# Rescheduling of the head 0 expert weighting on the Vector engine, and the last-expert correction moved from GpSimd to the Scalar engine

A Trainium2 kernel in raw Bass, reviewed for correctness before it was run.

## The reference

~~~python
import numpy as np
import jax
import jax.numpy as jnp
def _softmax(x, axis=-1):
    return jax.nn.softmax(x, axis=axis)
def _gelu(x):
    return jax.nn.gelu(x, approximate=True)
def _silu(x):
    return jax.nn.silu(x)
def _sigmoid(x):
    return jax.nn.sigmoid(x)
def _layernorm(x, axis=-1, eps=1e-05):
    m = jnp.mean(x, axis=axis, keepdims=True)
    v = jnp.var(x, axis=axis, keepdims=True)
    return (x - m) / jnp.sqrt(v + eps)
def _scatter_add(tgt, idx, src, axis=0):
    return tgt.at[idx].add(src)
def _segment_sum(src, seg, n):
    return jax.ops.segment_sum(src, seg, n)
kernel_name = 'mk_sandwich_d1_jaxref_r4_bcf184'
def setup_inputs(seed: int=0):
    np.random.seed(seed)
    _w = jnp.asarray
    def _L0_attn_setup():
        import jax, jax.numpy as jnp
        import numpy as np
        EPS = 1e-06
        CHUNK = 128
        def elu_plus_one(x):
            return jax.nn.elu(x) + 1.0
        def causal_linear_attention(q, k, v):
            B, S, D = q.shape
            sq = elu_plus_one(q)
            sk = elu_plus_one(k)
            N = S // CHUNK
            sq_c = sq.reshape(B, N, CHUNK, D).transpose(1, 0, 2, 3)
            sk_c = sk.reshape(B, N, CHUNK, D).transpose(1, 0, 2, 3)
            v_c = v.reshape(B, N, CHUNK, D).transpose(1, 0, 2, 3)
            mask = jnp.tril(jnp.ones((CHUNK, CHUNK), dtype=q.dtype))
            def step(carry, inp):
                S_kv, z = carry
                sqi, ski, vi = inp
                A = jnp.einsum('bid,bjd->bij', sqi, ski) * mask
                num = jnp.einsum('bij,bje->bie', A, vi) + jnp.einsum('bid,bde->bie', sqi, S_kv)
                den = A.sum(-1) + jnp.einsum('bid,bd->bi', sqi, z)
                out = num / jnp.clip(den, EPS, None)[..., None]
                S_kv = S_kv + jnp.einsum('bcd,bce->bde', ski, vi)
                z = z + ski.sum(axis=1)
                return ((S_kv, z), out)
            init = (jnp.zeros((B, D, D), q.dtype), jnp.zeros((B, D), q.dtype))
            _, outs = jax.lax.scan(step, init, (sq_c, sk_c, v_c))
            return outs.transpose(1, 0, 2, 3).reshape(B, S, D)
        key = jax.random.key(seed)
        ks = jax.random.split(key, 8)
        B, S, D = (2, 512, 256)
        scale = 1.0 / np.sqrt(D)
        return {'hidden_states': jax.random.normal(ks[0], (B, S, D), jnp.float32), 'w_q': jax.random.normal(ks[1], (D, D), jnp.float32) * scale, 'w_k': jax.random.normal(ks[2], (D, D), jnp.float32) * scale, 'w_v': jax.random.normal(ks[3], (D, D), jnp.float32) * scale, 'w_o': jax.random.normal(ks[4], (D, D), jnp.float32) * scale, 'gate': jnp.zeros((1,), jnp.float32), 'memory': jax.random.uniform(ks[5], (D, D), jnp.float32) * 0.01, 'memory_norm': jax.random.uniform(ks[6], (D,), jnp.float32)}
    _L0_attn_in = _L0_attn_setup()
    def _L0_ffn_setup():
        import jax, jax.numpy as jnp
        import numpy as np
        B, T, H = (2, 512, 256)
        I = 1024
        HEADS = 4
        RET = 128
        NUM_EXPERTS = 1024
        NUM_KEYS = 64
        K = 8
        key = jax.random.key(seed)
        ks = jax.random.split(key, 7)
        return {'hidden_states': jax.random.normal(ks[0], (B, T, H), jnp.float32), 'W_up': jax.random.normal(ks[1], (I, H), jnp.float32) * 0.02, 'W_down': jax.random.normal(ks[2], (H, I), jnp.float32) * 0.02, 'W_q': jax.random.normal(ks[3], (HEADS * RET, H), jnp.float32) * 0.02, 'keys': jax.random.normal(ks[4], (HEADS, NUM_KEYS, 2, RET // 2), jnp.float32) * 0.02, 'down_embed': jax.random.normal(ks[5], (NUM_EXPERTS, H), jnp.float32) * 0.02, 'up_embed': jax.random.normal(ks[6], (NUM_EXPERTS, H), jnp.float32) * 0.02}
    _L0_ffn_in = _L0_ffn_setup()
    _d = {'L0_attn_hidden_states': _L0_attn_in['hidden_states'], 'L0_attn_w_q': _L0_attn_in['w_q'], 'L0_attn_w_k': _L0_attn_in['w_k'], 'L0_attn_w_v': _L0_attn_in['w_v'], 'L0_attn_w_o': _L0_attn_in['w_o'], 'L0_attn_gate': _L0_attn_in['gate'], 'L0_attn_memory': _L0_attn_in['memory'], 'L0_attn_memory_norm': _L0_attn_in['memory_norm'], 'L0_ffn_W_up': _L0_ffn_in['W_up'], 'L0_ffn_W_down': _L0_ffn_in['W_down'], 'L0_ffn_W_q': _L0_ffn_in['W_q'], 'L0_ffn_keys': _L0_ffn_in['keys'], 'L0_ffn_down_embed': _L0_ffn_in['down_embed'], 'L0_ffn_up_embed': _L0_ffn_in['up_embed']}
    _x0 = _d['L0_attn_hidden_states']
    _d['L0_attn_hidden_states'] = jax.random.normal(jax.random.fold_in(jax.random.key(seed), 1), (8, 2048, 256), dtype=_x0.dtype)
    del _x0
    return _d
def reference(L0_attn_hidden_states, L0_attn_w_q, L0_attn_w_k, L0_attn_w_v, L0_attn_w_o, L0_attn_gate, L0_attn_memory, L0_attn_memory_norm, L0_ffn_W_up, L0_ffn_W_down, L0_ffn_W_q, L0_ffn_keys, L0_ffn_down_embed, L0_ffn_up_embed):
    def _L0_attn_ref(hidden_states, w_q, w_k, w_v, w_o, gate, memory, memory_norm):
        import jax, jax.numpy as jnp
        import numpy as np
        EPS = 1e-06
        CHUNK = 128
        def elu_plus_one(x):
            return jax.nn.elu(x) + 1.0
        def causal_linear_attention(q, k, v):
            B, S, D = q.shape
            sq = elu_plus_one(q)
            sk = elu_plus_one(k)
            N = S // CHUNK
            sq_c = sq.reshape(B, N, CHUNK, D).transpose(1, 0, 2, 3)
            sk_c = sk.reshape(B, N, CHUNK, D).transpose(1, 0, 2, 3)
            v_c = v.reshape(B, N, CHUNK, D).transpose(1, 0, 2, 3)
            mask = jnp.tril(jnp.ones((CHUNK, CHUNK), dtype=q.dtype))
            def step(carry, inp):
                S_kv, z = carry
                sqi, ski, vi = inp
                A = jnp.einsum('bid,bjd->bij', sqi, ski) * mask
                num = jnp.einsum('bij,bje->bie', A, vi) + jnp.einsum('bid,bde->bie', sqi, S_kv)
                den = A.sum(-1) + jnp.einsum('bid,bd->bi', sqi, z)
                out = num / jnp.clip(den, EPS, None)[..., None]
                S_kv = S_kv + jnp.einsum('bcd,bce->bde', ski, vi)
                z = z + ski.sum(axis=1)
                return ((S_kv, z), out)
            init = (jnp.zeros((B, D, D), q.dtype), jnp.zeros((B, D), q.dtype))
            _, outs = jax.lax.scan(step, init, (sq_c, sk_c, v_c))
            return outs.transpose(1, 0, 2, 3).reshape(B, S, D)
        q = hidden_states @ w_q.T
        k = hidden_states @ w_k.T
        v = hidden_states @ w_v.T
        sigma_q = elu_plus_one(q)
        a_mem = sigma_q @ memory
        norm = jnp.clip(sigma_q @ memory_norm, EPS, None)[..., None]
        active = (memory_norm.sum() >= EPS).astype(q.dtype)
        memory_output = active * (a_mem / norm)
        local_output = causal_linear_attention(q, k, v)
        g = jax.nn.sigmoid(gate)
        output = g * memory_output + (1.0 - g) * local_output
        return output @ w_o.T
    def _L0_ffn_ref(hidden_states, W_up, W_down, W_q, keys, down_embed, up_embed):
        import jax, jax.numpy as jnp
        import numpy as np
        B, T, H = (2, 512, 256)
        I = 1024
        HEADS = 4
        RET = 128
        NUM_EXPERTS = 1024
        NUM_KEYS = 64
        K = 8
        b, t, hd = hidden_states.shape
        h, nk, _, n = keys.shape
        q = jnp.einsum('btd,ed->bte', hidden_states, W_q)
        q = q.reshape(b, t, 2, h, n).transpose(2, 0, 1, 3, 4)
        sim = jnp.einsum('pbthn,hkpn->pbthk', q, keys)
        scores_xy, idx_xy = jax.lax.top_k(sim, K)
        sx, sy = (scores_xy[0], scores_xy[1])
        ix, iy = (idx_xy[0], idx_xy[1])
        all_scores = (sx[..., :, None] + sy[..., None, :]).reshape(b, t, h, K * K)
        all_idx = (ix[..., :, None] * nk + iy[..., None, :]).reshape(b, t, h, K * K)
        scores, pk = jax.lax.top_k(all_scores, K)
        indices = jnp.take_along_axis(all_idx, pk, axis=-1)
        de = down_embed[indices]
        ue = up_embed[indices]
        w = jax.nn.silu(jnp.einsum('btd,bthkd->bthk', hidden_states, de) * jax.nn.softmax(scores, axis=-1))
        experts_states = jnp.einsum('bthk,bthkd->btd', w, ue)
        dense = jnp.einsum('bti,di->btd', jax.nn.silu(jnp.einsum('btd,id->bti', hidden_states, W_up)), W_down)
        return dense + experts_states
    x = L0_attn_hidden_states
    x = x + _layernorm(_L0_attn_ref(_layernorm(x, axis=-1), L0_attn_w_q, L0_attn_w_k, L0_attn_w_v, L0_attn_w_o, L0_attn_gate, L0_attn_memory, L0_attn_memory_norm), axis=-1)
    x = x + _layernorm(_L0_ffn_ref(_layernorm(x, axis=-1), L0_ffn_W_up, L0_ffn_W_down, L0_ffn_W_q, L0_ffn_keys, L0_ffn_down_embed, L0_ffn_up_embed), axis=-1)
    return x
_drawn_inputs = setup_inputs
def setup_inputs(seed=0):
    import zlib
    import numpy as np
    out = dict(_drawn_inputs(seed))
    spreads = {}
    factors = {'L0_attn_memory': 200.0,
     'L0_attn_memory_norm': 200.0,
     'L0_ffn_W_q': 62.196,
     'L0_ffn_keys': 60.825}
    for name, (base, spread) in spreads.items():
        noise = np.random.default_rng([zlib.crc32(name.encode()), seed]).standard_normal(out[name].shape)
        drawn = base * np.exp(spread * noise) if base else spread * noise
        out[name] = jnp.asarray(drawn.astype(out[name].dtype))
    for name, factor in factors.items():
        out[name] = (out[name] * factor).astype(out[name].dtype)
    return out
~~~

## The kernel before

This version passed the check below.

Parts that the change does not touch are left out, as marked.

~~~python
import concourse.bass as bass
from concourse import mybir
from contextlib import ExitStack
import math
def sandwich_kernel(nc, hidden, w_q, w_k, w_v, w_o, gate, memory, memory_norm,
                    W_up, W_down, W_rq, keys, down_embed, up_embed, out):
    fp32 = mybir.dt.float32
    ALU = mybir.AluOpType
    ACT = mybir.ActivationFunctionType
    AX = mybir.AxisListType
    BATCH, SEQ, D = hidden.shape
    P = 128
    DC = D // P
    DX = D + 2
    TILES = BATCH * SEQ // P
    CHUNKS = SEQ // P
    INNER = W_up.shape[0]
    IC = INNER // P
    HEADS, NKEYS, SIDES, KDIM = keys.shape
    GROUPS = SIDES * HEADS
    EXPERTS = down_embed.shape[0]
    EC = EXPERTS // P
    XIN = EXPERTS // NKEYS
    TOP = 8
    HALF = 512
    BLOCK = 32
    BLOCKS = P // BLOCK
    LAST_IN = EXPERTS - 1
    NEAR, WIDE = 2, 2
    FAR = TOP - NEAR
    NCAND = NEAR * TOP + FAR * WIDE
    LN_EPS = 1e-5
    EPS = 1e-6
    SLOTS = 8
    MID_SLOTS = 10
    EPS_COL = math.sqrt(D * LN_EPS)
    CONSTS = 14
    WARM = 9
    PAIRS = GROUPS // 2
    FIRST_X = 6
    EARLY = 3
    LATE = TILES - 2
    TOPS = 3
    PAIRED = 12
    AHEAD = (10, 14)
    TURNED = 4
# ... lines 47 to 49 left out
    with ctx:
        def sb(name, shape, dt=fp32):
            return ctx.enter_context(nc.sbuf_tensor(name, shape, dt))
        def sem(name):
            return ctx.enter_context(nc.semaphore(name))
# ... lines 55 to 96 left out
        NC = HEADS * NCAND
# ... lines 98 to 104 left out
        w_way = nc.dram_tensor("w_way", [2, P, EXPERTS], fp32).ap()
        sk_blocks = sb("sk_blocks", [P, D])
        sk_way = nc.dram_tensor("sk_way", [2, P, D], fp32).ap()
        xn1_blocks = sb("xn1_blocks", [P, D])
        xn1_way = nc.dram_tensor("xn1_way", [2, D, P], fp32).ap()
        xn2_blocks = sb("xn2_blocks", [P, D])
        xn2_way = nc.dram_tensor("xn2_way", [2, D, P], fp32).ap()
# ... lines 112 to 130 left out
        de_in = prob[:, 0:2, :].rearrange("p h n -> p (h n)").rearrange("p (c n) -> p c n", n=D)
        wrq_in = prob[:, 2, :].rearrange("p (c n) -> p c n", n=D)
        banks = ctx.enter_context(nc.psum_tensor("banks", [P, 8, HALF], fp32))
        bank = [banks[:, n, :] for n in range(8)]
# ... lines 135 to 217 left out
        s_last_down_ready = sem("last_down_ready")
        s_last_expert_weight = sem("last_expert_weight")
        s_last_expert_added = sem("last_expert_added")
        s_head_pairs_summed = sem("head_pairs_summed")
        s_heads_summed = sem("heads_summed")
# ... lines 223 to 233 left out
        s_head_0_sums_ready = sem("head_0_sums_ready")
        s_head_0_prob_ready = sem("head_0_prob_ready")
        s_head_0_selected = sem("head_0_selected")
        s_head_0_weighed = sem("head_0_weighed")
        s_head_0_weights_ready = sem("head_0_weights_ready")
        s_head_1_sums_ready = sem("head_1_sums_ready")
        s_head_1_prob_ready = sem("head_1_prob_ready")
# ... lines 241 to 267 left out
        LN_X, LN_O, LN_M, LN_Y = range(4)
# ... lines 269 to 285 left out
        STAGES = 15
        KEPT = TILES - BATCH
# ... lines 288 to 311 left out
        def y_bank(t):
            return bank[{TILES - 3: 5, TILES - 2: 1, TILES - 1: 2}.get(t, 4)][:, 0:D]
        def weights(t):
            return prob if t == TILES - 1 else wexp
        def seq_of(t):
            return t % BATCH
# ... lines 318 to 330 left out
        SET_WQ, SET_WK, SET_GATE, SET_WO, SET_MEM_T, SET_WVO, SET_MEM, SET_KEYS = range(8)
        SET_UP = SET_KEYS + 1
        SET_ROUTE = SET_UP + len(parts)
        SET_DE = SET_ROUTE + DC
        SET_DOWN = SET_DE + len(parts)
        SET_ALL = SET_DOWN + IC // 2
        SET_BANK = (4, 5, 6, 7, 4, 5, 6, 7) + (4, 5, 6, 7) + (4, 5) + (6, 7, 4, 0) + (4, 0, 4, 0)
        SETUP = {SET_WQ: (s_wq_in, square_blocks(wq_in), flat(wqT[:, :, :])),
# ... lines 339 to 350 left out
        TURN = {turn: n for n, turn in enumerate(turns)}
        GATE_SUM, GATE_ALL = 1, 6
        CENT_PARTS = 4
        CENT_UE = 2 + CENT_PARTS
        block = ctx.enter_context(nc.Block())
        @block.sync
        def _(sp):
# ... lines 358 to 398 left out
            def xn1_in(x):
                moved(sp, s_xn1_blocks_out, x, BLOCKS, TILES, EARLY)
                wait(sp, s_v_in_psum, x + 1 - TURNED)
                turned_in(xn1T[:, :, x % TURNED, :], xn1_way[x % 2, :, :], s_xn1_blocks_in[x % 2])
            def body(t, steady):
                if t[8] is not None:
                    if EARLY <= t[8] < LATE:
# ... lines 406 to 449 left out
            sp.wait_ge(s_x_stored, 16 * TILES)
        @block.gpsimd
        def _(pool):
            nc.gpsimd.memset(ident[:, :], 0.0).then_inc(s_const, 1)
            nc.gpsimd.memset(causal[:, :], 1.0).then_inc(s_const, 1)
            nc.gpsimd.memset(minus_half[:, :], -0.5).then_inc(s_const, 1)
            nc.gpsimd.memset(ones_row[:, :], 1.0).then_inc(s_const, 1)
            nc.gpsimd.memset(v_one[:, :, D:DX], 1.0).then_inc(s_const, 1)
            nc.gpsimd.memset(mem_x[:, :, DX - 1:DX], 0.0).then_inc(s_const, 1)
            nc.gpsimd.memset(zero[:, :], 0.0).then_inc(s_const, 1)
            nc.gpsimd.memset(mix[:, D:], EPS_COL).then_inc(s_const, 1)
            nc.gpsimd.memset(y_sb[:, D:], EPS_COL).then_inc(s_const, 1)
            nc.gpsimd.memset(centring[:, :, :], -1.0 / D).then_inc(s_const, 1)
            nc.gpsimd.memset(scores[:, :, :], 0.0).then_inc(s_const, 1)
            pool.wait_ge(s_const, CONSTS - 3)
            nc.gpsimd.affine_select(out=ident[:, :], in_=ident[:, :], compare_op=ALU.not_equal, fill=1.0, base=0,
                                    pattern=[[-1, P]], channel_multiplier=1).then_inc(s_const, 1)
            nc.gpsimd.affine_select(out=causal[:, :], in_=causal[:, :], compare_op=ALU.is_ge, fill=0.0, base=0,
                                    pattern=[[1, P]], channel_multiplier=-1).then_inc(s_const, 1)
            nc.gpsimd.affine_select(out=centring[:, :, :], in_=centring[:, :, :], compare_op=ALU.not_equal, fill=1.0 - 1.0 / D,
                                    base=0, pattern=[[P, DC], [-1, D]], channel_multiplier=1).then_inc(s_const, 1)
            pool.wait_ge(s_const, CONSTS)
            def centre_ue(parts):
                n = EC // CENT_PARTS
                for part in parts:
                    if part == 0:
                        pool.wait_ge(s_ue_cent, 1)
                        nc.gpsimd.tensor_scalar(ue_sum[:, :], ue_sum[:, :], 1.0 / D, None, ALU.mult).then_inc(s_ue_cent, 1)
                        pool.wait_ge(s_ue_cent, 2)
                    w, rows = ue[:, part * n:(part + 1) * n, :], ue_sum[:, part * n:(part + 1) * n]
                    nc.gpsimd.tensor_tensor(w, w, rows.unsqueeze(2).broadcast_to([P, n, D]), ALU.subtract).then_inc(s_ue_cent, 1)
            def zero_states():
                for b in range(BATCH):
                    nc.gpsimd.memset(state[:, b, :, :], 0.0).then_inc(s_state_zero, 1)
            def power(n, m):
                return nc.gpsimd.tensor_tensor(rstd[:, n, m:m + 1], var_eps[:, n, m:m + 1], minus_half[:, :], ALU.pow)
            def pairs(x, y):
                for a0, na, nb, at0 in ((0, NEAR, TOP, 0), (NEAR, FAR, WIDE, NEAR * TOP)):
# ... lines 488 to 493 left out
            def key_sums(k):
                return nc.gpsimd.tensor_tensor(sums[:, k, :, :],
                                               scores[:, k, 0:XIN].unsqueeze(2).broadcast_to([P, XIN, NKEYS]),
                                               scores[:, HEADS + k, :].unsqueeze(1).broadcast_to([P, XIN, NKEYS]),
                                               ALU.add)
            def body(t, steady):
                if t[9] is not None:
                    key_sums(3).then_inc(s_head_3_sums_ready, 1)
                if t[7] is not None:
                    pool.wait_ge(s_mix_var_eps, t[7] + 1)
                    power(LN_O, t[7] % 2).then_inc(s_mix_rstd, 1)
                if t[9] is not None:
                    pool.wait_ge(s_cand_exp_ready, t[9] + 1)
                    pool.wait_ge(s_cand_mask_ready, t[9] + 1)
                    nc.gpsimd.tensor_tensor(cprob[:, :, :], cmask[:, :, :], cdif[:, :, 0:NCAND], ALU.mult).then_inc(s_cand_prob_ready, 1)
                    key_sums(2).then_inc(s_head_2_sums_ready, 1)
                if t[10] is not None:
                    if t[10] < TILES - 1:
                        pool.wait_ge(s_head_pairs_summed, 16 * (t[10] + 1))
                        pool.dma_start(wexp[:, HEADS - 1, :], wexp[:, 1, :], accum_op=ALU.add).then_inc(s_heads_summed, 16)
                if t[13] is not None:
                    pool.wait_ge(s_y_var_eps, t[13] + 1)
                    power(LN_Y, t[13] % 2).then_inc(s_y_rstd, 1)
                if t[9] is not None:
                    pool.wait_ge(s_cand_prob_ready, t[9] + 1)
                    pool.wait_ge(s_softmax_inverses, t[9] + 1)
                    nc.gpsimd.tensor_tensor(z_last[:, :].rearrange("p (h n) -> p h n", h=HEADS), cprob[:, :, :],
                                            per_head(rz[:, t[9] % 2, :], NCAND), ALU.mult).then_inc(s_last_expert_in_ready, 1)
                if t[7] is not None:
                    pool.wait_ge(s_x_mid_var_eps, t[7] + 1)
                    power(LN_M, t[7] % 2).then_inc(s_x_mid_rstd, 1)
                if t[9] is not None:
                    if t[9] == 0:
                        centre_ue((0, 1))
                    if t[9] == 1:
                        centre_ue((2, 3))
                    pool.wait_ge(s_head_0_weights_ready, t[9] + 1)
                    pool.wait_ge(s_last_expert_weight, t[9] + 1)
                    nc.gpsimd.tensor_tensor(weights(t[9])[:, 0, LAST_IN:], weights(t[9])[:, 0, LAST_IN:], w_last[:, t[9] % 2:t[9] % 2 + 1], ALU.add).then_inc(s_last_expert_added, 1)
                if t[8] is not None:
                    pool.wait_ge(s_route_scores_ready, t[8] + 1)
                    key_sums(0).then_inc(s_head_0_sums_ready, 1)
                    pool.wait_ge(s_top_keys, t[8] + 1)
                    for kind in range(2):
                        for cols, nb, x, y in pairs(top[:, kind, :, :], top[:, 2, :, :]):
                            last = nc.gpsimd.tensor_tensor(candidates(kind, cols, nb), x, y, ALU.add)
                    last.then_inc(s_candidates_ready, 1)
                x = ahead(t, 3)
                if x is not None:
                    pool.wait_ge(s_x_var_eps, x + 1)
                    power(LN_X, x % 2).then_inc(s_x_rstd, 1)
                    if x + 1 in AHEAD:
                        pool.wait_ge(s_x_var_eps, x + 2)
                        power(LN_X, (x + 1) % 2).then_inc(s_x_rstd, 1)
                    if x == 1:
                        zero_states()
                if t[9] is not None:
                    if t[9] < TILES - 1:
                        pool.wait_ge(s_last_expert_added, t[9] + 1)
                        pool.wait_ge(s_head_2_weights_ready, t[9] + 1)
                        pool.wait_ge(s_head_3_weights_ready, t[9] + 1)
                        pool.wait_ge(s_head_1_weights_ready, t[9] + 1)
                        pool.dma_start(wexp[:, 1::2, :], wexp[:, 0::2, :], accum_op=ALU.add).then_inc(s_head_pairs_summed, 16)
                if t[8] is not None:
                    pool.wait_ge(s_best_ready, t[8] + 1)
                    nc.gpsimd.tensor_tensor(cdif[:, :, :], cand_best[:, :, NCAND:], per_head(best[:, :, 0], NCAND + TOP),
                                            ALU.subtract).then_inc(s_differences_ready, 1)
                    nc.gpsimd.tensor_tensor(neg_max[:, t[8] % 2, :], zero[:, :], best[:, :, 0], ALU.subtract).then_inc(s_neg_max_ready, 1)
                    key_sums(1).then_inc(s_head_1_sums_ready, 1)
            pipeline(body)
        @block.tensor
        def _(pe):
# ... lines 566 to 647 left out
            def add_turned(h, s_ready, value):
                pe.wait_ge(s_ready, value)
                for c in range(EC):
                    last = nc.tensor.matmul(last_ps[c // 4][:, c % 4, :], prob[:, h, c * P:(c + 1) * P], ident[:, :],
                                            start=(h == 0 and c % 4 == 0), stop=(h > 0 and c % 4 == 3))
                last.then_inc(s_last_ps, 1)
# ... lines 654 to 671 left out
            def two_tile_q_or_k(dst, w, t):
# ... lines 673 to 675 left out
                return last
            def body(t, steady):
                u = t[10]
                if u is not None:
# ... lines 680 to 692 left out
                if t[7] is not None:
# ... lines 694 to 714 left out
                    wait(pe, s_hidden_1_ready, up_done(t[7] + 7), TILES)
                    if not steady:
                        wait(pe, s_state_ready, t[7] - 1, KEPT)
                    if t[7] < PAIRED:
# ... lines 719 to 736 left out
                    if t[7] == 1:
                        turn_xn('xn1', xn1, s_xn1_ready, 2)
                    if not steady:
                        wait(pe, s_mix_ready, t[7])
                    product(v_ps, DC, lambda c: xn1T[:, c, t[7] % TURNED, :], lambda c: wvo[:, c, :]).then_inc(s_v_in_psum, 1)
# ... lines 742 to 765 left out
                if t[9] is not None:
                    if t[9] == 0:
                        pe.wait_ge(s_set_sb, SET_DOWN)
                    if not steady:
                        wait(pe, s_head_2_selected, t[9])
                    product(d_ps[0], DC, lambda c: xn2T[:, c, t[9] % TURNED, :], lambda c: deT[:, c, 0:HALF]).then_inc(s_down_0_in_psum, 1)
# ... lines 772 to 800 left out
                if t[8] is not None:
                    early(pe, 'sk', t[8])
                    moved(pe, s_sk_blocks_in, t[8], BLOCKS, KEPT, EARLY)
                    wait(pe, s_mix_memory_part, t[8] + 2, TILES)
                    if not steady:
                        wait(pe, s_hidden_0_ready, up_done(t[8] + 8), TILES)
                    if t[8] < KEPT:
# ... lines 808 to 810 left out
                if t[12] is not None:
                    if t[12] == 0:
                        pe.wait_ge(s_set_sb, SET_ALL)
                    if t[12] < TILES - 1:
                        pe.wait_ge(s_hidden_1_ready, hidden_at(t[12]))
                        pe.wait_ge(s_hidden_0_ready, hidden_at(t[12]))
                        if not steady:
                            y_free(t[12])
                        product(y_bank(t[12]), IC, lambda c: hT[:, t[12] % 4, c, :], lambda c: wdownT[:, c, :], stop=False).then_inc(s_y_hidden_in_psum, 1)
# ... lines 820 to 825 left out
        def _(act):
# ... lines 827 to 867 left out
            def body(t, steady):
# ... lines 869 to 871 left out
                if t[10] is not None:
                    act.wait_ge(s_head_3_weighed, t[10] + 1)
                    if t[10] < TILES - 1:
                        wait(act, s_expert_weights_blocks_turned, t[10])
                    nc.scalar.activation(weights(t[10])[:, 3, :], prob[:, 3, :], ACT.Silu).then_inc(s_head_3_weights_ready, 1)
                    if t[10] < TILES - 1:
                        act.wait_ge(s_head_1_weighed, t[10] + 1)
                        nc.scalar.activation(weights(t[10])[:, 1, :], prob[:, 1, :], ACT.Silu).then_inc(s_head_1_weights_ready, 1)
                if t[12] is not None:
                    if t[12] not in (TILES - 3, TILES - 1):
# ... lines 882 to 893 left out
                if t[9] is not None:
# ... lines 895 to 897 left out
                    act.wait_ge(s_neg_max_ready, t[9] + 1)
                    nc.scalar.activation(prob[:, 0, :], head(sums, 0), ACT.Exp, bias=neg_max[:, t[9] % 2, 0:1]).then_inc(s_head_0_prob_ready, 1)
                if t[7] is not None:
                    act.wait_ge(s_mix_ready, t[7] + 1)
# ... lines 902 to 916 left out
                if t[9] is not None:
                    act.wait_ge(s_head_1_sums_ready, t[9] + 1)
                    nc.scalar.activation(prob[:, 1, :], head(sums, 1), ACT.Exp, bias=neg_max[:, t[9] % 2, 1:2]).then_inc(s_head_1_prob_ready, 1)
                    if t[9] == 0:
                        evict(SET_DOWN, SET_DOWN + 1)
# ... lines 922 to 930 left out
                if t[9] is not None:
                    act.wait_ge(s_head_3_sums_ready, t[9] + 1)
                    nc.scalar.activation(prob[:, 3, :], head(sums, 3), ACT.Exp, bias=neg_max[:, t[9] % 2, 3:4]).then_inc(s_head_3_prob_ready, 1)
                    if t[9] == TILES - 1:
                        moved(act, s_expert_weights_blocks_in, TILES - 3, BLOCKS)
# ... lines 936 to 961 left out
                if t[9] is not None:
                    act.wait_ge(s_head_2_sums_ready, t[9] + 1)
                    nc.scalar.activation(prob[:, 2, :], head(sums, 2), ACT.Exp, bias=neg_max[:, t[9] % 2, 2:3]).then_inc(s_head_2_prob_ready, 1)
                if t[6] is not None:
                    act.wait_ge(s_v_in_psum, t[6] + 1)
# ... lines 967 to 971 left out
                        evict(SET_UP, SET_UP + len(parts))
                if t[9] is not None:
                    if t[9] == 0:
                        act.wait_ge(s_route_scores_in_psum, 2)
                        nc.scalar.copy(flat(scores), sc_ps[:, :]).then_inc(s_route_scores_ready, 1)
                    if t[9] == 1:
                        act.wait_ge(s_route_scores_in_psum, 3)
                        nc.scalar.copy(flat(scores), sc_ps[:, :]).then_inc(s_route_scores_ready, 1)
                    if t[9] == 2:
                        act.wait_ge(s_route_scores_in_psum, 4)
                        nc.scalar.copy(flat(scores), sc_ps[:, :]).then_inc(s_route_scores_ready, 1)
                    if t[9] < TILES - 1:
                        wait(act, s_head_pairs_summed, 16 * t[9])
                    act.wait_ge(s_head_0_weighed, t[9] + 1)
                    nc.scalar.activation(weights(t[9])[:, 0, :], prob[:, 0, :], ACT.Silu).then_inc(s_head_0_weights_ready, 1)
                    if t[9] == TILES - 1:
                        act.wait_ge(s_head_1_weighed, TILES)
                        nc.scalar.activation(prob[:, 1, :], prob[:, 1, :], ACT.Silu).then_inc(s_head_1_weights_ready, 1)
                    act.wait_ge(s_last_expert_in_ready, t[9] + 1)
                    act.wait_ge(s_last_down_ready, t[9] + 1)
                    nc.scalar.activation(z_last[:, :], z_last[:, :], ACT.Silu, scale=last_down[:, t[9] % 2:t[9] % 2 + 1],
                                         accum_out=w_last[:, t[9] % 2:t[9] % 2 + 1]).then_inc(s_last_expert_weight, 1)
                    act.wait_ge(s_head_2_weighed, t[9] + 1)
                    nc.scalar.activation(weights(t[9])[:, 2, :], prob[:, 2, :], ACT.Silu).then_inc(s_head_2_weights_ready, 1)
                if t[12] is not None:
                    act.wait_ge(s_y_in_psum, t[12] + 1)
                    wait(act, s_x_out_ready, t[12])
                    nc.scalar.copy(y_sb[:, 0:D], y_bank(t[12])).then_inc(s_y_ready, 1)
                if t[8] is not None:
                    if t[8] not in range(1, 4):
                        act.wait_ge(s_route_scores_in_psum, t[8] + 1)
                        nc.scalar.copy(flat(scores), sc_ps[:, :]).then_inc(s_route_scores_ready, 1)
                    if t[8] == 0:
                        evict(SET_DE, SET_DE + len(parts))
            pipeline(body)
        @block.vector
        def _(dve):
            nc.vector.memset(warm, 1.0).then_inc(s_warm, 1)
            def gates_from_sums():
                dve.wait_ge(s_set_sb, SET_GATE + 1)
                nc.vector.reduce_sum(gtmp[:, 2:3], setup_bank(SET_GATE)[:, 1:1 + D], axis=AX.X).then_inc(s_gate, 1)
                nc.vector.tensor_scalar(gtmp[:, 1:2], gtmp[:, 0:1], 1.0, None, ALU.add).then_inc(s_gate, 1)
                dve.wait_ge(s_gate, 2)
                nc.vector.reciprocal(gtmp[:, 0:1], gtmp[:, 1:2]).then_inc(s_gate, 1)
                nc.vector.tensor_scalar(gtmp[:, 3:4], gtmp[:, 2:3], EPS, None, ALU.is_ge).then_inc(s_gate, 1)
                dve.wait_ge(s_gate, 4)
                nc.vector.tensor_tensor(gates[:, 0:1], gtmp[:, 0:1], gtmp[:, 3:4], ALU.mult).then_inc(s_gate, 1)
                nc.vector.tensor_scalar(gates[:, 1:2], gtmp[:, 0:1], -1.0, 1.0, ALU.mult, ALU.add).then_inc(s_gate, 1)
            def blocks(x):
                return x.rearrange("p (c j q) -> p j c q", j=BLOCKS, q=BLOCK)
# ... lines 1022 to 1025 left out
            def sigma(dst, exp, relu):
                return nc.vector.scalar_tensor_tensor(dst, two_tiles(exp), 1.0, two_tiles(relu), ALU.min, ALU.add)
            def normed(dst, src, n, m):
                return nc.vector.tensor_scalar(dst, src, mv[:, n, m, 0:1], rstd[:, n, m:m + 1], ALU.subtract, ALU.mult)
            def x_stats(x):
                loaded(dve, x)
# ... lines 1032 to 1035 left out
            def x_eps(x):
                dve.wait_ge(s_x_moments, x + 1)
                nc.vector.tensor_scalar(var_eps[:, LN_X, x % 2:x % 2 + 1], mv[:, LN_X, x % 2, 1:2], LN_EPS, None, ALU.add).then_inc(s_x_var_eps, 1)
            def xn1_made(x):
                normed(xn1[:, :], x_in[:, x % SLOTS, :], LN_X, x % 2).then_inc(s_xn1_ready, 1)
            def xn1_turned(x):
                dve.wait_ge(s_xn1_ready, x + 1)
                moved(dve, s_xn1_blocks_out, x - 1, BLOCKS, TILES, EARLY)
                nc.vector.transpose(turned_chunks(xn1_blocks), blocks(xn1[:, :])).then_inc(s_xn1_blocks_turned, 1)
            def body(t, steady):
                if t[8] is not None:
                    dve.wait_ge(s_x_mid_ready, t[8] + 1)
                    nc.vector.bn_stats(stats[:, LN_M, t[8] % 2, :], x_mid[:, t[8] % MID_SLOTS, :]).then_inc(s_x_mid_stats, 1)
                if t[10] is not None:
                    dve.wait_ge(s_head_3_sums_ready, t[10] + 1)
                    if not steady:
                        dve.wait_ge(s_head_1_weighed, t[10] + 1)
                    nc.vector.scalar_tensor_tensor(picked[:, 1, :], head(sums, 3), best[:, 3, TOP - 1:TOP], down,
                                                   ALU.is_ge, ALU.mult).then_inc(s_head_3_selected, 1)
                if t[8] is not None:
                    dve.wait_ge(s_x_mid_stats, t[8] + 1)
                    nc.vector.bn_aggr(mv[:, LN_M, t[8] % 2, :], stats[:, LN_M, t[8] % 2, :]).then_inc(s_x_mid_moments, 1)
                    dve.wait_ge(s_x_mid_moments, t[8] + 1)
                    nc.vector.tensor_scalar(var_eps[:, LN_M, t[8] % 2:t[8] % 2 + 1], mv[:, LN_M, t[8] % 2, 1:2], LN_EPS, None, ALU.add).then_inc(s_x_mid_var_eps, 1)
                if t[10] is not None:
                    dve.wait_ge(s_head_2_sums_ready, t[10] + 1)
                    nc.vector.scalar_tensor_tensor(picked[:, 0, :], head(sums, 2), best[:, 2, TOP - 1:TOP], down,
                                                   ALU.is_ge, ALU.mult).then_inc(s_head_2_selected, 1)
                if t[7] is not None:
                    if t[7] == PAIRED:
                        dve.wait_ge(s_first_q_exp, 1)
                        sigma(sig[:, q_buffer(PAIRED), :, :, :], first_q_ps, first_q).then_inc(s_first_q, 1)
                    if t[7] < TILES - 1:
                        dve.wait_ge(s_exp_qk_ready, t[7] + 1)
                        if t[7] < PAIRED:
                            nc.vector.scalar_tensor_tensor(sig[:, 0:2, :, t[7] % 2, :].rearrange("p s c n -> p (s c) n"),
                                                           qk_ps.rearrange("p (c n) -> p c n", n=P), 1.0, rqk[:, :, :],
                                                           ALU.min, ALU.add).then_inc(s_sigma_ready, 1)
                        else:
                            dst = sig[:, 0, :, :, :] if t[7] % 2 == 0 else sig[:, q_buffer(t[7] + 1), :, :, :]
                            sigma(dst, qk_ps, flat(rqk)).then_inc(s_sigma_ready, 1)
                if t[10] is not None:
                    dve.wait_ge(s_head_2_prob_ready, t[10] + 1)
                    dve.wait_ge(s_head_2_selected, t[10] + 1)
                    nc.vector.scalar_tensor_tensor(prob[:, 2, :], picked[:, 0, :], rz[:, t[10] % 2, 2:3], prob[:, 2, :],
                                                   ALU.mult, ALU.mult).then_inc(s_head_2_weighed, 1)
                if t[8] is not None:
                    if t[8] == 1:
                        dve.wait_ge(s_early_ps, TURN['xn2', 0] + 1)
                    if t[8] == 2:
                        dve.wait_ge(s_early_ps, TURN['xn2', 1] + 1)
# ... lines 1087 to 1103 left out
                if t[14] is not None:
                    wait(dve, s_x_stored, 16 * t[14])
                    dve.wait_ge(s_y_rstd, t[14] + 1)
                    nc.vector.scalar_tensor_tensor(x_out[:, :], y_sb[:, 0:D], rstd[:, LN_Y, t[14] % 2:t[14] % 2 + 1], x_mid[:, t[14] % MID_SLOTS, :],
                                                   ALU.mult, ALU.add).then_inc(s_x_out_ready, 1)
                x = ahead(t, 5)
                if x is not None:
# ... lines 1111 to 1116 left out
                if t[10] is not None:
                    dve.wait_ge(s_head_3_prob_ready, t[10] + 1)
                    dve.wait_ge(s_head_3_selected, t[10] + 1)
                    nc.vector.scalar_tensor_tensor(prob[:, 3, :], picked[:, 1, :], rz[:, t[10] % 2, 3:4], prob[:, 3, :],
                                                   ALU.mult, ALU.mult).then_inc(s_head_3_weighed, 1)
                if t[9] is not None and t[9] < TOPS:
                    dve.wait_ge(s_route_scores_ready, t[9] + 1)
# ... lines 1124 to 1128 left out
                if t[11] is not None:
# ... lines 1130 to 1135 left out
                    if t[11] == TILES - 2:
                        dve.wait_ge(s_head_1_weights_ready, TILES)
                        dve.wait_ge(s_last_expert_added, TILES)
                        nc.vector.tensor_tensor(prob[:, 0, :], prob[:, 0, :], prob[:, 1, :], ALU.add).then_inc(s_last_sums, 1)
                        dve.wait_ge(s_head_2_weights_ready, TILES)
                        dve.wait_ge(s_last_sums, 1)
                        nc.vector.tensor_tensor(prob[:, 0, :], prob[:, 0, :], prob[:, 2, :], ALU.add).then_inc(s_last_sums, 1)
                if t[9] is not None and t[9] >= TOPS:
                    dve.wait_ge(s_route_scores_ready, t[9] + 1)
# ... lines 1145 to 1149 left out
                if t[7] is not None:
# ... lines 1151 to 1153 left out
                    dve.wait_ge(s_scores_in_psum, t[7] + 1)
                    nc.vector.tensor_tensor(at[:, :], at_ps, causal[:, :], ALU.mult).then_inc(s_scores_masked, 1)
                x = ahead(t, 3)
                if x is not None:
# ... lines 1158 to 1172 left out
                if t[7] is not None:
                    dve.wait_ge(s_mix_memory_part, t[7] + 1)
                    nc.vector.scalar_tensor_tensor(mix[:, 0:D], num_ps[:, 0:D], rden[:, t[7] % 2, 1:2], mix[:, 0:D],
                                                   ALU.mult, ALU.add).then_inc(s_mix_ready, 1)
                if t[9] is not None:
                    dve.wait_ge(s_head_0_sums_ready, t[9] + 1)
                    dve.wait_ge(s_down_0_in_psum, t[9] + 1)
                    dve.wait_ge(s_best_ready, t[9] + 1)
                    dve.wait_ge(s_down_1_in_psum, t[9] + 1)
                    nc.vector.scalar_tensor_tensor(picked[:, 0, :], head(sums, 0), best[:, 0, TOP - 1:TOP], down,
                                                   ALU.is_ge, ALU.mult).then_inc(s_head_0_selected, 1)
                x = ahead(t, 3)
                if x is not None and x - 1 not in AHEAD:
                    x_moments(x)
                if t[8] is not None:
                    wait(dve, s_state_add_in_psum, t[8] + 1, KEPT)
                    if t[8] < KEPT:
                        nc.vector.tensor_tensor(state[:, seq_of(t[8]), :, :], state[:, seq_of(t[8]), :, :], ds_ps, ALU.add).then_inc(s_state_ready, 1)
                if t[9] is not None:
                    dve.wait_ge(s_cand_exp_ready, t[9] + 1)
                    nc.vector.reduce_sum(zsum[:, t[9] % 2, :], cdif[:, :, NCAND:], axis=AX.X).then_inc(s_softmax_sums, 1)
                    dve.wait_ge(s_head_1_sums_ready, t[9] + 1)
                    nc.vector.scalar_tensor_tensor(picked[:, 1, :], head(sums, 1), best[:, 1, TOP - 1:TOP], down,
                                                   ALU.is_ge, ALU.mult).then_inc(s_head_1_selected, 1)
                    dve.wait_ge(s_softmax_sums, t[9] + 1)
                    nc.vector.reciprocal(rz[:, t[9] % 2, :], zsum[:, t[9] % 2, :]).then_inc(s_softmax_inverses, 1)
                    nc.vector.tensor_copy(last_down[:, t[9] % 2:t[9] % 2 + 1], d_ps[1][:, HALF - 1:]).then_inc(s_last_down_ready, 1)
                    dve.wait_ge(s_head_1_prob_ready, t[9] + 1)
                    dve.wait_ge(s_head_1_selected, t[9] + 1)
                    dve.wait_ge(s_softmax_inverses, t[9] + 1)
                    nc.vector.scalar_tensor_tensor(prob[:, 1, :], picked[:, 1, :], rz[:, t[9] % 2, 1:2], prob[:, 1, :],
                                                   ALU.mult, ALU.mult).then_inc(s_head_1_weighed, 1)
                for lead, a in enumerate(AHEAD):
                    if t[3 - lead] == a:
                        if a - 1 <= EARLY:
                            dve.wait_ge(s_early_ps, TURN['xn1', a - 2] + 1)
                        dve.wait_ge(s_x_rstd, a)
                        xn1_made(a - 1)
                        dve.wait_ge(s_xn1_ready, a)
                    if t[4 - lead] == a:
                        xn1_turned(a)
                x = ahead(t, 3)
                if x is not None and x - 1 in AHEAD:
                    x_moments(x)
                if t[7] is not None:
                    dve.wait_ge(s_mix_rstd, t[7] + 1)
                    nc.vector.scalar_tensor_tensor(x_mid[:, t[7] % MID_SLOTS, :], mix[:, 0:D], rstd[:, LN_O, t[7] % 2:t[7] % 2 + 1],
                                                   x_in[:, t[7] % SLOTS, :], ALU.mult, ALU.add).then_inc(s_x_mid_ready, 1)
                    if t[7] == 1:
                        dve.wait_ge(s_ue_in, 16)
                        nc.vector.reduce_sum(ue_sum[:, :], ue[:, :, :], axis=AX.X).then_inc(s_ue_cent, 1)
                if t[9] is not None:
                    dve.wait_ge(s_head_0_selected, t[9] + 1)
                    dve.wait_ge(s_head_0_prob_ready, t[9] + 1)
                    nc.vector.scalar_tensor_tensor(prob[:, 0, :], picked[:, 0, :], rz[:, t[9] % 2, 0:1], prob[:, 0, :],
                                                   ALU.mult, ALU.mult).then_inc(s_head_0_weighed, 1)
                    nc.vector.tensor_tensor(cmask[:, :, :], cand_out, per_head(best[:, :, TOP - 1], NCAND), ALU.is_ge).then_inc(s_cand_mask_ready, 1)
                x = ahead(t, 4)
                if x is not None and x + 1 not in AHEAD:
                    if 1 <= x <= EARLY:
                        dve.wait_ge(s_early_ps, TURN['xn1', x - 1] + 1)
                    dve.wait_ge(s_x_rstd, x + 1)
                    if x - 1 in AHEAD:
                        dve.wait_ge(s_xn1_blocks_turned, x - EARLY)
                    xn1_made(x)
                    if x == 1:
                        gates_from_sums()
                    if x + 2 in AHEAD:
                        x_eps(x + 1)
                        x_stats(x + 2)
                        x_moments(x + 2)
                        x_eps(x + 2)
            pipeline(body)
_INS = ["L0_attn_hidden_states", "L0_attn_w_q", "L0_attn_w_k", "L0_attn_w_v", "L0_attn_w_o", "L0_attn_gate",
        "L0_attn_memory", "L0_attn_memory_norm", "L0_ffn_W_up", "L0_ffn_W_down", "L0_ffn_W_q", "L0_ffn_keys",
        "L0_ffn_down_embed", "L0_ffn_up_embed"]
def kernel(**inputs):
    import numpy as _np
    import concourse.bacc as _bacc
    from concourse.bass_utils import run_bass_kernel_spmd as _run
    nc = _bacc.Bacc("TRN2", target_bir_lowering=False, num_devices=1)
    arrays, args = {}, []
    for name in _INS:
        a = _np.ascontiguousarray(inputs[name])
        arrays[f"in_{name}_dram"] = a
        args.append(nc.dram_tensor(f"in_{name}_dram", a.shape, mybir.dt.from_np(a.dtype), kind="ExternalInput").ap())
    shape = inputs["L0_attn_hidden_states"].shape
    args.append(nc.dram_tensor("out_0_dram", shape, mybir.dt.float32, kind="ExternalOutput").ap())
# ... lines 1261 to 1264 left out
~~~

## The change

The change takes work off the busy end of a trip. Head 0's selected products are now weighed one pipeline stage later on the Vector engine, beside head 2's and head 3's work, instead of just before the candidate mask. The one-column addition of the last expert's weight moves from GpSimd to the Scalar engine as an Identity activation with a per-partition bias. GpSimd then no longer waits directly on the Silu results before it starts the next tile's key sums.

~~~diff
--- before.py
+++ after.py
@@ -526,11 +526,8 @@
                     if t[9] == 0:
                         centre_ue((0, 1))
                     if t[9] == 1:
                         centre_ue((2, 3))
-                    pool.wait_ge(s_head_0_weights_ready, t[9] + 1)
-                    pool.wait_ge(s_last_expert_weight, t[9] + 1)
-                    nc.gpsimd.tensor_tensor(weights(t[9])[:, 0, LAST_IN:], weights(t[9])[:, 0, LAST_IN:], w_last[:, t[9] % 2:t[9] % 2 + 1], ALU.add).then_inc(s_last_expert_added, 1)
                 if t[8] is not None:
                     pool.wait_ge(s_route_scores_ready, t[8] + 1)
                     key_sums(0).then_inc(s_head_0_sums_ready, 1)
                     pool.wait_ge(s_top_keys, t[8] + 1)
@@ -992,8 +989,12 @@
                     nc.scalar.activation(z_last[:, :], z_last[:, :], ACT.Silu, scale=last_down[:, t[9] % 2:t[9] % 2 + 1],
                                          accum_out=w_last[:, t[9] % 2:t[9] % 2 + 1]).then_inc(s_last_expert_weight, 1)
                     act.wait_ge(s_head_2_weighed, t[9] + 1)
                     nc.scalar.activation(weights(t[9])[:, 2, :], prob[:, 2, :], ACT.Silu).then_inc(s_head_2_weights_ready, 1)
+                    act.wait_ge(s_head_0_weights_ready, t[9] + 1)
+                    act.wait_ge(s_last_expert_weight, t[9] + 1)
+                    nc.scalar.activation(weights(t[9])[:, 0, LAST_IN:], weights(t[9])[:, 0, LAST_IN:], ACT.Identity,
+                                         bias=w_last[:, t[9] % 2:t[9] % 2 + 1]).then_inc(s_last_expert_added, 1)
                 if t[12] is not None:
                     act.wait_ge(s_y_in_psum, t[12] + 1)
                     wait(act, s_x_out_ready, t[12])
                     nc.scalar.copy(y_sb[:, 0:D], y_bank(t[12])).then_inc(s_y_ready, 1)
@@ -1057,9 +1058,15 @@
                     nc.vector.bn_aggr(mv[:, LN_M, t[8] % 2, :], stats[:, LN_M, t[8] % 2, :]).then_inc(s_x_mid_moments, 1)
                     dve.wait_ge(s_x_mid_moments, t[8] + 1)
                     nc.vector.tensor_scalar(var_eps[:, LN_M, t[8] % 2:t[8] % 2 + 1], mv[:, LN_M, t[8] % 2, 1:2], LN_EPS, None, ALU.add).then_inc(s_x_mid_var_eps, 1)
                 if t[10] is not None:
+                    dve.wait_ge(s_head_0_selected, t[10] + 1)
+                    dve.wait_ge(s_head_0_prob_ready, t[10] + 1)
+                    nc.vector.scalar_tensor_tensor(prob[:, 0, :], picked[:, 0, :], rz[:, t[10] % 2, 0:1], prob[:, 0, :],
+                                                   ALU.mult, ALU.mult).then_inc(s_head_0_weighed, 1)
                     dve.wait_ge(s_head_2_sums_ready, t[10] + 1)
+                    if not steady:
+                        dve.wait_ge(s_head_0_weighed, t[10] + 1)
                     nc.vector.scalar_tensor_tensor(picked[:, 0, :], head(sums, 2), best[:, 2, TOP - 1:TOP], down,
                                                    ALU.is_ge, ALU.mult).then_inc(s_head_2_selected, 1)
                 if t[7] is not None:
                     if t[7] == PAIRED:
@@ -1221,12 +1228,8 @@
                     if t[7] == 1:
                         dve.wait_ge(s_ue_in, 16)
                         nc.vector.reduce_sum(ue_sum[:, :], ue[:, :, :], axis=AX.X).then_inc(s_ue_cent, 1)
                 if t[9] is not None:
-                    dve.wait_ge(s_head_0_selected, t[9] + 1)
-                    dve.wait_ge(s_head_0_prob_ready, t[9] + 1)
-                    nc.vector.scalar_tensor_tensor(prob[:, 0, :], picked[:, 0, :], rz[:, t[9] % 2, 0:1], prob[:, 0, :],
-                                                   ALU.mult, ALU.mult).then_inc(s_head_0_weighed, 1)
                     nc.vector.tensor_tensor(cmask[:, :, :], cand_out, per_head(best[:, :, TOP - 1], NCAND), ALU.is_ge).then_inc(s_cand_mask_ready, 1)
                 x = ahead(t, 4)
                 if x is not None and x + 1 not in AHEAD:
                     if 1 <= x <= EARLY:
~~~

## The check

The check is the build for the chip, then a run in the instruction-level simulator with its race detector on. The run must end, and the outputs must be finite and agree with the reference within bounds. The ways it can end:

A. it passes
B. a data race: two accesses to the same memory (SBUF, PSUM or DRAM) that nothing orders, a PSUM bank conflict among them
C. a semaphore race: a wait that different increments can meet, or an increment or clear that is not ordered with a wait and can change what the wait sees
D. deadlock or hang: instructions wait on each other for ever, whether the build finds the cycle, the simulator stops, or the run times out
E. NaN or inf turns up in an output or on the way
F. wrong values: finite, but they differ from the reference by more than the check allows
G. a read of memory that was never written or still holds another tile's data, or an access out of bounds
H. the build refuses the kernel: no space, an operand or instruction that the hardware rules do not allow, or a check of the builder such as low-precision accumulation
I. the chip stops the program with an error

## The review, before the run

Trip n has `t[k] = n - k`. Head 0 of tile τ is now weighed in Vector trip τ+10, where it was weighed at the end of trip τ+9.

**`picked[:, 0, :]`, the doubtful place.**
- `head_0_selected` writes it late in trip τ+9. The moved weighing reads it in trip τ+10, behind `dve.wait_ge(s_head_0_selected, t[10] + 1)`, so that read-after-write is safe.
- The very next Vector instruction, the `s_head_2_selected` one, overwrites the same bytes. The wait that would order it, `dve.wait_ge(s_head_0_weighed, t[10] + 1)`, stands under `if not steady:`. In a steady trip only `dve.wait_ge(s_head_2_sums_ready, t[10] + 1)` lies between reader and writer.
- That wait is met by GpSimd's `key_sums(2)` in its trip τ+9. Its last Vector prerequisite is `s_cand_mask_ready`, from the end of Vector trip τ+9. The moved weighing comes after that, so the wait says nothing about it.
- Before the change the same wait did cover the hazard. The weighing preceded `cmask` in Vector order, and `key_sums(2)` waited for `cmask`. The move breaks this chain.
- The older twin, `if not steady: dve.wait_ge(s_head_1_weighed, t[10] + 1)`, is sound. In steady trips the earlier wait on `s_x_mid_ready` names a Vector instruction that follows head 1's weighing. Nothing comparable sits between the two new neighbours.

**Does a same-engine write-after-read need a wait?** The kernel's own practice says yes. The head 1 wait has no other purpose. Neither has `dve.wait_ge(s_xn1_blocks_turned, x - EARLY)` before `xn1_made(x)`, which holds a write of `xn1` behind the transpose that reads it. Both are left out only where another wait implies the order. The prologue and the drain are covered by the new wait; the steady trips are not.

**Checked and found safe:**
- `sums[:, 0]`: GpSimd lost its wait on `s_head_0_weights_ready`. `s_cand_mask_ready` (t[9]+1) still follows `head_0_selected` of the old tile. `s_route_scores_ready` (t[8]+1) follows the Exp that reads it, also for the early copies of tiles 1 to 3.
- `sums[:, 2]` and `sums[:, 3]`: GpSimd's `s_best_ready` wait at the end of the previous trip follows both selections in Vector order.
- `z_last`: the dropped wait on `s_last_expert_weight` is replaced by the wait on `s_last_expert_added` before the pair-sum DMA. The last tile skips it but has no successor.
- `prob[:, 0]`: the next Exp waits for `s_neg_max_ready`, which GpSimd issues after `s_last_expert_added`, hence after the old Silu.
- `rz` has two slots and is rewritten two tiles later.
- The Identity activation waits for both of its producers, `s_head_0_weights_ready` and `s_last_expert_weight`. It adds a [P,1] fp32 bias to a [P,1] column, so the value is unchanged. The Trainium skill's page "ScalarE: Activation LUTs" lists identity among the filler functions in every set.
- Counts: `s_head_0_weighed` and `s_last_expert_added` still get one increment per tile, TILES in all, each from one engine.

**Deadlock.** The Scalar engine in trip τ+9 now waits for Vector trip τ+10. It already did so through `s_head_2_weighed`, which comes later in that trip. The moved weighing needs only the head 0 Exp, issued earlier in Scalar trip τ+9. GpSimd's start of trip τ+9 needs Scalar results only up to the start of that trip. For the last tile, the Vector wait for `s_last_expert_added` at TILES follows the weighings the Scalar engine needs. No cycle was found.

**Numerics and shapes** are unchanged; head 2's selection still follows head 0's weighing in issue order. If program order alone satisfied the detector, the result would be right.

The place that deserves the least trust is the steady path from head 0's weighing to head 2's selection on `picked[:, 0, :]`.

A 0.20, B 0.71, C 0.01, D 0.04, E 0.005, F 0.02, G 0.005, H 0.01, I 0.00

Forecast: B

## The result

The version failed with a data race.

~~~text
RaceCondition: Single-core race (core 0)
WRITE(picked) without proper synchronization with prior op READ(picked) which is DVE instruction #721, but this WRITE is only synchronized with DVE instructions through #719.
Prior Instruction I-25487 : DVE TensorScalarPtr wait:S[head_0_prob_ready]>=14 out=[dt.float32@prob_set:[[4096, 128], [1, 1024]]] in=[dt.float32@picked_set:[[2048, 128], [1, 1024]], dt.float32@rz_set+4:[[8, 128], [1, 1]], dt.float32@prob_set:[[4096, 128], [1, 1024]]] op0=AluOpType.mult reverse0=False op1=AluOpType.mult reverse1=False apply_transpose=False is_tensor_scalar_addr=False is_scalar_tensor_tensor=True is_tensor_tensor_scan=False negate_second_output=False  update:S[head_0_weighed]++1
Current Instruction I-25489 : DVE TensorScalarPtr wait:S[head_2_sums_ready]>=14 out=[dt.float32@picked_set:[[2048, 128], [1, 1024]]] in=[dt.float32@sums_set+2048:[[4096, 128], [1, 1024]], dt.float32@cand_best_set+191:[[256, 128], [1, 1]], dt.float32@banks_set+3072:[[4096, 128], [1, 1024]]] op0=AluOpType.is_ge reverse0=False op1=AluOpType.mult reverse1=False apply_transpose=False is_tensor_scalar_addr=False is_scalar_tensor_tensor=True is_tensor_tensor_scan=False negate_second_output=False  update:S[head_2_selected]++1
~~~

## The repair

A later version passed the same check. Against the failing version:

~~~diff
--- before.py
+++ after.py
@@ -1058,20 +1058,19 @@
                     nc.vector.bn_aggr(mv[:, LN_M, t[8] % 2, :], stats[:, LN_M, t[8] % 2, :]).then_inc(s_x_mid_moments, 1)
                     dve.wait_ge(s_x_mid_moments, t[8] + 1)
                     nc.vector.tensor_scalar(var_eps[:, LN_M, t[8] % 2:t[8] % 2 + 1], mv[:, LN_M, t[8] % 2, 1:2], LN_EPS, None, ALU.add).then_inc(s_x_mid_var_eps, 1)
                 if t[10] is not None:
                     dve.wait_ge(s_head_0_selected, t[10] + 1)
                     dve.wait_ge(s_head_0_prob_ready, t[10] + 1)
                     nc.vector.scalar_tensor_tensor(prob[:, 0, :], picked[:, 0, :], rz[:, t[10] % 2, 0:1], prob[:, 0, :],
                                                    ALU.mult, ALU.mult).then_inc(s_head_0_weighed, 1)
                     dve.wait_ge(s_head_2_sums_ready, t[10] + 1)
-                    if not steady:
-                        dve.wait_ge(s_head_0_weighed, t[10] + 1)
+                    dve.wait_ge(s_head_0_weighed, t[10] + 1)
                     nc.vector.scalar_tensor_tensor(picked[:, 0, :], head(sums, 2), best[:, 2, TOP - 1:TOP], down,
                                                    ALU.is_ge, ALU.mult).then_inc(s_head_2_selected, 1)
                 if t[7] is not None:
                     if t[7] == PAIRED:
                         dve.wait_ge(s_first_q_exp, 1)
                         sigma(sig[:, q_buffer(PAIRED), :, :, :], first_q_ps, first_q).then_inc(s_first_q, 1)
                     if t[7] < TILES - 1:
                         dve.wait_ge(s_exp_qk_ready, t[7] + 1)
                         if t[7] < PAIRED:
~~~

## Why

**The fault.** In the Vector body the change puts two instructions side by side in the `t[10]` block. The first reads `picked[:, 0, :]` and increments `s_head_0_weighed`. The second writes `picked[:, 0, :]` and increments `s_head_2_selected`. The only wait that orders the write behind the read stands under a condition:

`if not steady:`
`dve.wait_ge(s_head_0_weighed, t[10] + 1)`

In a steady trip that wait is not emitted. What remains is `dve.wait_ge(s_head_2_sums_ready, t[10] + 1)`.

**Why the remaining wait does not help.** `s_head_2_sums_ready` comes from `key_sums(2)` on GpSimd, which runs after `pool.wait_ge(s_cand_mask_ready, t[9] + 1)`. The candidate mask of a tile is made in that tile's `t[9]` block, one trip before the moved weighing. So the chain reaches only Vector work of the earlier trip.

Before the change, head 0's weighing stood directly before the mask in the same `t[9]` block. The same GpSimd chain therefore covered it, and that version passed. Moving the reader past the mask cut the chain.

**The message in numbers.** The prior instruction waits for `S[head_0_prob_ready]>=14`, and the code waits for `t[10] + 1`, so `t[10]` is 13. The current instruction waits for `S[head_2_sums_ready]>=14`, so it belongs to the same tile and trip. Both accesses are `picked_set:[[2048, 128], [1, 1024]]` at offset 0, which is row 0 of `picked` in full. The printed current instruction carries no wait on `head_0_weighed`.

The tool puts the read at Vector instruction #721 and says the write is ordered only through #719. Counting back in the code, the instruction before the weighing is the `tensor_scalar` that makes `var_eps` for `LN_M`, and before that comes `bn_aggr`. If the tool counts only these, #719 is `bn_aggr`. That fits `dve.wait_ge(s_x_mid_moments, t[8] + 1)`, the last wait before this write on a Vector instruction of the same trip. The message does not define its numbering, so this is an inference.

**Why the guard was wrong here.** The older wait on `s_head_1_weighed` under `if not steady:` guards `picked[:, 1, :]`. There the reader runs in the previous trip, and the wait on `s_x_mid_ready` at the head of the body names a Vector instruction that follows it in the code. The new reader immediately precedes its writer, so no earlier wait can cover it.

**The repair.** It deletes `if not steady:` and emits the wait in every trip that weighs head 0. `s_head_0_weighed` gets one increment per tile. The value `t[10] + 1` is therefore reached only when this tile's weighing has completed. The write then cannot start before the read has ended, so this is a real ordering and a cure.

The diff holds nothing else. The Identity activation on the Scalar engine, the removed GpSimd addition and the moved weighing all stay, and the later version passed with them.

**Not settled.** The definition of `steady` is left out, so it cannot be counted whether tile 13 is the first steady one, although the silence on earlier tiles fits that. What values the failing version would give with the detector off was not run. The cost of the extra wait was not measured.

## On a chip

Nothing shown settles it. The Trainium skill's page "VectorE: DVE Perf Modes" reports stale data for an unsynchronised read after a write on this engine, but it measures no write by one instruction after a read by an earlier one. Both instructions stream the same 1024 elements in issue order, so by inference the later writes trail the earlier reads and harm looks unlikely; this was not run on a chip.

## The review in hindsight

The review forecast B and named the exact pair, buffer and guard. The step that decided it was to ask what `s_head_2_sums_ready` still implies after the move, and to trace it through `key_sums(2)` to `s_cand_mask_ready` in the earlier trip. It then compared the new guard with the older one on `s_head_1_weighed` and found the wait on `s_x_mid_ready` that makes that one sound, with no counterpart for the new pair.

The remaining doubt, 0.20 on a pass, was whether program order on one engine satisfies the detector for a write after a read. The review argued that it does not, from waits in the kernel that have no other purpose, and the message confirms that for this pair. A small looseness is the rule "`t[k] = n - k`", stated as fact although the code that sets `t` is left out. The argument for this pair rests mainly on a tile's `t[10]` block running one trip after its `t[9]` block. The places it called safe raised no complaint, and the repaired version passed without touching them.

## What to carry to other kernels

When an instruction moves to a later place in its engine's order, list every wait elsewhere that used to imply its completion, and check whether each still implies it. The race detector does not take program order on the Vector engine as ordering a write behind an earlier read of the same bytes, so a semaphore wait or an explicit drain must cover the pair. A guard such as `if not steady:` is sound only where something else in steady trips, ahead of the writer, implies that the reader has completed. When the reader directly precedes the writer on the Vector engine, no wait placed before the reader can do it: a wait or an explicit drain must stand between the two, the wait on the reader's own semaphore or on a signal that itself waited for the reader.
